# A change to a kernel

A Trainium2 kernel in raw Bass. Each change is traced through the code before it is run; then its result is given, and at the end why.

## The inputs

The reference program's inputs, by name, type and shape:

~~~text
x: float32 [8, 512, 256]
cond_256: float32 [8, 64]
cond_64: float32 [8, 64]
L0_cond_input_basis: float32 [64, 256]
L0_cond_mode_to_rank: float32 [64, 64]
L0_cond_output_basis: float32 [64, 256]
L0_ffn_router_w: float32 [256, 8]
L0_ffn_w1: float32 [8, 256, 512]
L0_ffn_w2: float32 [8, 512, 256]
L1_cond_q_right: float32 [4, 64]
L1_cond_spectral_gate: float32 [1, 1, 1, 64]
L1_ffn_wqkv: float32 [2, 256, 1536]
L1_ffn_q_scale: float32 [2, 64]
L1_ffn_k_scale: float32 [2, 64]
L1_ffn_wo: float32 [2, 512, 256]
L1_ffn_ln_g: float32 [2, 256]
L1_ffn_ln_b: float32 [2, 256]
L1_ffn_w1: float32 [2, 256, 1364]
L1_ffn_b1: float32 [2, 1364]
L1_ffn_w2: float32 [2, 682, 256]
L1_ffn_b2: float32 [2, 256]
~~~

## The kernel

This version passes the check below. Parts that the changes do not touch are left out, as marked.

~~~python
from contextlib import ExitStack
import concourse.bass as bass
from concourse import mybir
from concourse.alu_op_type import AluOpType as ALU
import numpy as np
F32 = mybir.dt.float32
BF16 = mybir.dt.bfloat16
U32 = mybir.dt.uint32
ACT = mybir.ActivationFunctionType
AX = mybir.AxisListType
P = 128
B, T, D = 8, 512, 256
DC = D // P
NW = T // P
K = 64
# ... lines 16 to 24 left out
N_MADE = 19
L = 2
H, DH = 8, 64
# ... lines 28 to 33 left out
LN_EPS = 1e-5
# ... lines 35 to 48 left out
        def st(kind, g=None, w=w):
# ... lines 50 to 61 left out
        return dict(kind=kind, s=s, l=l, **kw)
# ... lines 63 to 88 left out
def number(steps, c):
    out = []
    for st in steps:
        st = dict(st)
        kind, s = st["kind"], st["s"]
        st["use"] = c.take("use", USES.get(kind, 0))
        if kind in ("qkv", "rope", "norm", "turn", "turn_o"):
            st["win"] = c.take("win_" + kind, 1)
        if kind in ("score", "turn_p", "pv"):
# ... lines 98 to 103 left out
        for what in ("qkv", "turn", "turn_o", "wo", "gate", "value", "load"):
            st[what + "_use"] = c.n.get("last_" + what)
        st["x_use"] = c.n.get(f"last_x{s}")
        if kind in USES:
            c.n["last_" + kind] = st["use"] + USES[kind] - 1
        if kind in ("rotate", "down"):
# ... lines 110 to 112 left out
def schedule():
# ... lines 114 to 126 left out
    for what in ("turn", "turn_o"):
        assert c.n["last_" + what] - start["last_" + what] == per["use"]
    last = number(front([]) + section((1, 1), None, ffn_steps(0, 1) + out_steps(0))
                  + [x for x in ffn_steps(1, 1) if x] + out_steps(1), Counter(start))
    return first, body, last, per
def build(nc, x, cond_256, cond_64, L0_cond_input_basis, L0_cond_mode_to_rank, L0_cond_output_basis,
# ... lines 133 to 135 left out
    first, body, last, per = schedule()
# ... lines 137 to 139 left out
    assert per["pick"] == LOADS
    assert USE % NP == 0 and WIN % 4 == 0 and GRP % 4 == 0
    ITER = B // 2
    slots_x = nc.dram_tensor("slots_x", [SLOTS, XW], F32, kind="Internal").ap()
    slots_y = nc.dram_tensor("slots_y", [TILES * P, D], F32, kind="Internal").ap()
    SY = slots_y.rearrange("(t p) d -> t p d", p=P)
    x1 = nc.dram_tensor("x_after_moe", [B, P, NW, D], F32, kind="Internal").ap()
    with ExitStack() as whole:
# ... lines 148 to 151 left out
        sb, _, sem = scope(whole)
        ident = sb("ident", [P, P])
        mean_w = sb("mean_w", [P, P])
        ident_bf = sb("ident_bf", [P, P], BF16)
        mask = sb("mask", [P, 2, 2, 2 * P], BF16)
        tabs = sb("tabs", [P, L, 4, NW, DH])
        rot = sb("rot", [P, DC, D])
        wqkv = sb("wqkv", [P, L, DC, 3 * INNER])
        wo = sb("wo", [P, L, IC, D])
        w1 = sb("w1", [P, L, DC, 2 * HID])
        w2 = sb("w2", [P, L, NJ, D])
        lng = sb("lng", [P, L, DC])
        b1 = sb("b1", [P, L, 2, NJ])
        b2 = sb("b2", [P, L, DC])
        consts = sb("consts", [P, 4])
# ... lines 167 to 169 left out
        x1tok = sb("x1tok", [P, NW, D])
# ... lines 171 to 176 left out
        w2m = sb_e("w2m", [P, E, FC, D])
        tile_row = sb_e("tile_row", [1, TILES], U32)
        tile_expert = sb_e("tile_expert", [1, TILES], U32)
        with ExitStack() as st:
            sb, ps, sem = scope(st)
            rw = sb("rw", [P, DC, E])
            lnb = sb("lnb", [P, L, DC])
            b1raw = sb("b1raw", [P, L, 2, NJ])
            basis = sb("basis", [K, D])
# ... lines 186 to 188 left out
            outb = sb("outb", [K, D + E])
            outbT = sb("outbT", [P, DC, K])
            c256 = sb("c256", [P, B])
# ... lines 192 to 198 left out
            pace = sb("pace", [P, 10])
            prod = sb("prod", [K, K])
            srow = sb("srow", [K, 1])
            qr = sb("qr", [P, 4])
            nql = sb("nql", [P, 4])
            nqr = sb("nqr", [P, 4])
# ... lines 205 to 211 stand in the diff
            cterm = sb("cterm", [P, 4, 4])
            rtab = sb("rtab", [P, 4, NW, DH])
            sc = sb("sc", [P, L, 4, DH])
            iota_i = sb("iota_i", [P, E + 1], mybir.dt.int32)
            region_i = sb("region_i", [P, E + 1], mybir.dt.int32)
            lim_i = sb("lim_i", [P, T * B // P], mybir.dt.int32)
# ... lines 218 to 223 left out
            ones = sb("ones", [P, P])
            ones_bf = sb("ones_bf", [P, P], BF16)
            zero = sb("zero", [P, XW])
            xin = [sb(f"xin{i}", [P, NW, D]) for i in range(2)]
# ... lines 228 to 230 left out
            xo = [sb(f"xo{i}", [P, 2, NW, XW]) for i in range(2)]
            lg = sb("lg", [P, NW, E])
            m8 = sb("m8", [P, NW, 8])
            i8 = sb("i8", [P, NW, 8], U32)
            i8f = sb("i8f", [P, NW, 2])
            gap = sb("gap", [P, NW])
            eg = sb("eg", [P, NW])
            den = sb("den", [P, NW])
# ... lines 239 to 258 left out
            xb = ps("xb", [P, NW, 512])
            tb = [ps(f"tb{i}", [P, 512]) for i in range(2)]
            pb = ps("pb", [P, 512])
            rk = ps("rk", [P, 512])
            lnb_b = xb[:, 0, :]
            basis_in = sem("basis_in")
            ffn_w1_in = sem("ffn_w1_in")
            small_in = sem("small_in")
# ... lines 267 to 272 stand in the diff
            x_copied = sem("x_copied")
            proj_full = sem("proj_full_r")
            projT_done = sem("projT_done")
            hid_full = sem("hid_full")
            hidT_done = sem("hidT_done")
            hits_ready = sem("hits_ready")
# ... lines 279 to 284 left out
            passed = sem("passed")
            totals = sem("totals")
            pads_ready = sem("pads_ready")
            padded = sem("padded")
            lnb_full = sem("lnb_full")
            chain = sem("chain")
# ... lines 291 to 297 stand in the diff
                    n = [0]
                    def small_load(dst, src, eng=sp):
                        eng.dma_start(dst, src, allow_slow_non_contiguous=True).then_inc(small_in, 16)
                        n[0] += 1
                    sp.dma_start(raw[:, :], L0_cond_mode_to_rank).then_inc(basis_in, 16)
                    sp.dma_start(basis[:, :], L0_cond_input_basis).then_inc(basis_in, 16)
                    sp.dma_start(outb[:, 0:D], L0_cond_output_basis).then_inc(basis_in, 16)
                    for half in range(2):
                        small_load(c256[half * K:(half + 1) * K, :], cond_256.rearrange("b k -> k b"))
                        small_load(qr[half * K:(half + 1) * K, :], L1_cond_q_right.rearrange("q k -> k q"))
                        small_load(gate[half * K:(half + 1) * K, :],
# ... lines 309 to 311 left out
                    small_load(rtab[:, :, :, :], rotary.rearrange("k (w p) d -> p k w d", p=P))
                    for l in range(L):
                        for kind, src in ((0, L1_ffn_q_scale), (2, L1_ffn_k_scale)):
                            small_load(sc[:, l, kind, :], src[l].partition_broadcast(P))
                            small_load(sc[:, l, kind + 1, 0:DH // 2],
                                       src[l, DH // 2:DH].partition_broadcast(P))
                            small_load(sc[:, l, kind + 1, DH // 2:DH],
                                       src[l, 0:DH // 2].partition_broadcast(P))
# ... lines 320 to 322 left out
                    assert n[0] == N_SMALL, n[0]
                    for par in range(2):
                        sp.dma_start(xin[par][:, :, :], XROW[par]).then_inc(x_in[par], 16)
                    for l in range(L):
# ... lines 327 to 333 left out
                    for l in range(L):
# ... lines 335 to 352 left out
                    sp.wait_ge(layer_weights, 16 * 4 * L)
                @block.gpsimd
                def _(pool):
                    pool.memset(ident[:, :], 0.0).then_inc(made, 1)
                    pool.memset(ones[:, :], 1.0).then_inc(made, 1)
                    pool.memset(below[:, :], 0.0).then_inc(made, 1)
                    pool.memset(mask[:, :, :, :], 0.0).then_inc(made, 1)
                    pool.memset(earlier[:, :], 1.0).then_inc(made, 1)
                    pool.memset(ones_bf[:, :], 1.0).then_inc(made, 1)
                    pool.memset(zero[:, :], 0.0).then_inc(made, 1)
                    pool.iota(iota_i[:, :], [[1, E + 1]], base=0, channel_multiplier=0).then_inc(made, 1)
                    pool.iota(region_i[:, :], [[REGION, E + 1]], base=0, channel_multiplier=0).then_inc(made, 1)
                    pool.iota(lim_i[:, :], [[P, T * B // P]], base=0, channel_multiplier=0).then_inc(made, 1)
                    pool.iota(off_i[:, :], [[P, TILES]], base=0, channel_multiplier=0).then_inc(made, 1)
                    pool.iota(spare_idx[:, :], [[P, SPARE]], base=E * REGION, channel_multiplier=1).then_inc(made, 1)
                    pool.wait_ge(made, 12)
                    pool.affine_select(out=earlier[:, :], in_=earlier[:, :], compare_op=ALU.is_gt, fill=0.0,
                                       base=0, pattern=[[1, P]], channel_multiplier=-1).then_inc(made, 1)
                    pool.affine_select(out=ident[:, :], in_=ident[:, :], compare_op=ALU.not_equal, fill=1.0,
                                       base=0, pattern=[[-1, P]], channel_multiplier=1).then_inc(made, 1)
                    pool.affine_select(out=below[:, :], in_=below[:, :], compare_op=ALU.is_ge, fill=-1.0,
                                       base=0, pattern=[[1, K]], channel_multiplier=-1).then_inc(made, 1)
                    for par in range(2):
                        cur = mask[:, par, :, par * P:(par + 1) * P]
                        prev = mask[:, par, :, (1 - par) * P:(2 - par) * P]
                        pool.affine_select(out=cur, in_=cur, compare_op=ALU.is_ge, fill=MASKED, base=0,
                                           pattern=[[0, 2], [-1, P]], channel_multiplier=1).then_inc(made, 1)
                        pool.affine_select(out=prev, in_=prev, compare_op=ALU.is_ge, fill=MASKED, base=0,
                                           pattern=[[0, 2], [1, P]], channel_multiplier=-1).then_inc(made, 1)
                    def scatter(n, par):
                        pool.wait_ge(slot_ready, n + 2)
                        pool.wait_ge(xo_copied, n + 2)
                        pool.wait_ge(passed, n + 1)
                        pool.tensor_tensor(pace[:, 8:9], pace[:, 6:7], pace[:, 7:8], ALU.add).then_inc(passed, 1)
                        for k in range(2):
                            for w in range(NW):
                                g = k * NW + w
                                pool.indirect_dma_start(
                                    out=slots_x, out_offset=bass.IndirectOffsetOnAxis(ap=idx[par][:, g:g + 1], axis=0),
                                    in_=xo[par][:, k, w, :], in_offset=None).then_inc(scattered[par], 16)
                    for n in range(SPARE):
# ... lines 394 to 399 stand in the diff
                            scatter(i * 2 + par, par)
                    for s in scattered:
                        pool.wait_ge(s, 16 * G * (B // 2) + 16 * SPARE // 2)
                @block.tensor
                def _(pe):
                    pe.wait_ge(basis_in, 16 * 3)
                    pe.wait_ge(made, N_MADE)
# ... lines 407 to 411 left out
                    done(pe.transpose(pb[0:K, 0:K], raw[:, :], ident[0:K, 0:K]))
                    for c in range(DC):
                        pe.transpose(tb[0][:, c * K:(c + 1) * K], outb[:, c * P:(c + 1) * P], ident[0:K, 0:K])
                    for c in range(DC):
                        mm = pe.transpose(tb[1][:, c * K:(c + 1) * K], basis[:, c * P:(c + 1) * P], ident[0:K, 0:K])
                    done(mm)
                    assert n[0] == 3
                    def turn_x(par, n):
                        pe.wait_ge(x_in[par], n * 16 + 16)
                        for c in range(DC):
                            for w in range(NW):
                                mm = pe.transpose(tb[c][:, w * P:(w + 1) * P], xin[par][:, w, c * P:(c + 1) * P],
                                                  ident[:, :])
                            mm.then_inc(x_full, 1)
                    shifts_of = [(l, side, j) for l in range(L) for side in range(2) for j in range(NJ)]
# ... lines 427 to 432 left out
                    for k in range(K):
                        pe.wait_ge(v_prep, 3 + 3 * k)
                        pe.matmul(rk[0:K, k:K + k + 1], ident[0:K, k:k + 1].to_broadcast([K, K]), aug[:, k:K + k + 1],
# ... lines 436 to 438 left out
                        if k == K // 2 - 1:
                            pe.wait_ge(small_in, 16 * N_SMALL)
                            pe.wait_ge(ffn_w1_in, 16 * L)
# ... lines 442 to 446 left out
                    pe.wait_ge(v_prep, base)
                    pe.transpose(rk[0:K, 0:K], aug[:, K:2 * K], ident[0:K, 0:K]).then_inc(pe_prep, 1)
                    pe.wait_ge(v_prep, base + 1)
                    pe.matmul(pb[0:K, 0:K], rawT[:, :], UT[:, :], start=True, stop=True).then_inc(pe_prep, 1)
                    pe.wait_ge(v_prep, base + 3)
                    pe.matmul(rk[0:K, 0:1], prod[:, :], ones[0:K, 0:1], start=True, stop=True).then_inc(pe_prep, 1)
                    pe.wait_ge(small_in, 16 * N_SMALL)
# ... lines 454 to 456 left out
                    def rank(b):
# ... lines 458 to 461 left out
                        pe.matmul(out_, ones_bf[:, :], hits_before[:, :].unsqueeze(1).to_broadcast([P, G, E]),
# ... lines 463 to 468 left out
                    def sequence(i, par, last):
# ... lines 470 to 474 left out
                        if not last:
# ... lines 476 to 481 left out
                        for w in range(NW):
                            mm = pe.matmul(xb[:, w, 0:D + E], hidT[:, w * P:(w + 1) * P], outb[:, :],
                                           start=True, stop=True)
                        mm.then_inc(xo_full, 1)
                    pe.wait_ge(v_prep, base + 11)
# ... lines 487 to 496 left out
                def _(v):
                    n = [0]
                    def step(ins):
                        n[0] += 1
                        ins.then_inc(v_prep, 1)
                        v.wait_ge(v_prep, n[0])
                    v.wait_ge(made, N_MADE)
# ... lines 504 to 507 left out
                    v.tensor_copy(aug[:, K:2 * K], ident[0:K, 0:K])
                    step(v.tensor_scalar(prod[:, :], ident[0:K, 0:K], 1e-4, None, ALU.mult))
                    step(v.tensor_tensor(aug[:, 0:K], rk[0:K, 0:K], prod[:, :], ALU.add))
                    v.memset(mtr[:, K:P], 0.0)
                    for k, (s, n_) in enumerate(((xo_copied, 1), (passed, 1))):
                        v.memset(pace[:, k:k + 1], 0.0).then_inc(s, n_)
# ... lines 514 to 517 left out
                    step(v.memset(small[:, :], 0.0))
                    for k in range(K):
                        step(v.tensor_scalar(small[:, 1:2], aug[:, k:k + 1], below[:, k:k + 1], None, ALU.mult))
# ... lines 521 to 523 left out
                        step(v.tensor_scalar(row[:, live], rk[0:K, live], small[:, 1:2], None, ALU.mult))
                        step(v.scalar_tensor_tensor(aug[:, live], row[:, live], small[:, 0:1], aug[:, live],
                                                    ALU.mult, ALU.add))
                    v.wait_ge(lnb_full, 1)
                    v.wait_ge(small_b, 16 * 4 * L)
                    full_j = NJ - 1
                    pmv = lnb_b[:, 0:2 * L * NJ].rearrange("p (l s j) -> p l s j", l=L, s=2)
                    v.tensor_tensor(b1[:, :, :, 0:full_j], pmv[:, :, :, 0:full_j], b1raw[:, :, :, 0:full_j], ALU.add)
                    v.tensor_tensor(b1[0:HJ[-1], :, :, full_j:NJ], pmv[0:HJ[-1], :, :, full_j:NJ],
                                    b1raw[0:HJ[-1], :, :, full_j:NJ], ALU.add)
                    v.wait_ge(pe_prep, 3 + K + 1)
                    step(v.tensor_copy(UT[:, :], rk[0:K, 0:K]))
                    v.wait_ge(pe_prep, 3 + K + 2)
                    step(v.tensor_copy(mtr[:, 0:K], pb[0:K, 0:K]))
# ... lines 538 to 544 stand in the diff
                    v.wait_ge(pe_prep, 3 + K + 3)
                    step(v.tensor_scalar(small[:, 7:8], rk[0:K, 0:1], 0.0, 2.0, ALU.is_ge, ALU.mult))
                    step(v.tensor_scalar(small[:, 8:9], small[:, 7:8], -1.0, small[:, 6:7], ALU.add, ALU.mult))
                    step(v.tensor_scalar(srow[:, :], small[:, 8:9], small[:, 4:5], None, ALU.mult))
                    v.wait_ge(pe_prep, 3 + K + 4)
                    step(v.tensor_copy(outb[:, D:D + E], pb[0:K, 0:E]))
                    v.tensor_copy(iota8[:, 0:E], iota_i[:, 0:E])
                    for dst, src in ((region, region_i), (limit, lim_i),
                                     (offset, off_i)):
                        v.tensor_copy(dst[:, :], src[:, :])
# ... lines 555 to 557 left out
                    def link(b, ins):
                        m[0] += 1
                        ins.then_inc(chain, 1)
                        v.wait_ge(chain, b * CH + m[0])
                    def place(b, par):
                        v.wait_ge(rank_full, b + 1)
                        mine = hits[:, bass.ds(b, 1), :, :].rearrange("p o g e -> p (o g) e")
                        link(b, v.tensor_tensor(cand[:, :, :], rk[:, 0:G * E].rearrange("p (g e) -> p g e", g=G),
                                                region[:, 0:E].unsqueeze(1).to_broadcast([P, G, E]), ALU.add))
                        v.tensor_tensor(cand[:, :, :], cand[:, :, :], mine, ALU.mult)
                        link(b, v.tensor_reduce(hit_sum[:, :], mine.rearrange("p g e -> p e g"), AX.X, ALU.add))
                        link(b, v.tensor_reduce(slot_now[:, :], cand[:, :, :], AX.X, ALU.add))
                        v.tensor_tensor(hits_before[:, :], hits_before[:, :], hit_sum[:, :], ALU.add)
                        v.tensor_copy(slot[:, bass.ds(b, 1), :].rearrange("p o g -> p (o g)"), slot_now[:, :])
                        v.tensor_copy(idx[1 - par][:, :], slot_now[:, :]).then_inc(slot_ready, 1)
                    with v.Fori(0, B // 2) as i:
                        for par in range(2):
# ... lines 575 to 577 left out
                            v.tensor_scalar(projT[:, :], pb[0:K, :], c256[0:K, bass.ds(b, 1)], None, ALU.mult
# ... lines 579 to 584 left out
                            v.tensor_copy(lg[:, :, :], xb[:, :, D:D + E]).then_inc(lg_taken, 1)
                            v.wait_ge(lg_taken, b + 1)
                            v.memset(pace[:, 9:10], 0.0)
                            for w in range(NW):
                                last = v.max(m8[:, w, :], lg[:, w, :])
                            link(b, last)
                            v.tensor_tensor(gap[:, :], m8[:, :, 1], m8[:, :, 0], ALU.subtract).then_inc(gap_done, 1)
                            for w in range(NW):
                                last = v.max_index(i8[:, w, :], m8[:, w, :], lg[:, w, :])
                            link(b, last)
                            link(b, v.tensor_copy(i8f[:, :, :], i8[:, :, 0:2]))
                            for k in range(2):
                                last = v.tensor_tensor(
                                    hits[:, bass.ds(b + 1, 1), k * NW:(k + 1) * NW, :].rearrange("p o g e -> p (o g) e"),
                                    iota8[:, 0:E].unsqueeze(1).to_broadcast([P, NW, E]),
                                    i8f[:, :, k:k + 1].to_broadcast([P, NW, E]), ALU.is_equal)
                            last.then_inc(hits_ready, 1)
                            v.wait_ge(exp_done, b + 1)
                            link(b, v.tensor_scalar(den[:, :], eg[:, :], 1.0, 2.0, ALU.add, ALU.mult))
                            link(b, v.reciprocal(den[:, :], den[:, :]))
                            v.wait_ge(scattered[par], i * 16 * G + 16 * SPARE // 2)
                            v.tensor_copy(xo[par][:, 0, :, D], den[:, :])
                            link(b, v.tensor_tensor(xo[par][:, 1, :, D], eg[:, :], den[:, :], ALU.mult))
                            v.wait_ge(xo_copied, b + 2)
                            v.tensor_copy(xo[par][:, 1, :, 0:D], xo[par][:, 0, :, 0:D])
                            assert m[0] == CH, m[0]
# ... lines 611 to 614 left out
                    v.tensor_tensor(pad_start[:, :], count[0:1, :], region[0:1, 0:E], ALU.add).then_inc(pads_ready, 1)
                    link(B, v.tensor_tensor(over[:, :, :], count[:, :].unsqueeze(2).to_broadcast([P, E, T * B // P]),
                                            limit[:, :].unsqueeze(1).to_broadcast([P, E, T * B // P]), ALU.is_gt))
                    link(B, v.tensor_reduce(tiles[:, 0:E], over[:, :, :], AX.X, ALU.add))
                    link(B, v.tensor_copy(end[:, 0:1], tiles[:, 0:1]))
                    for e in range(1, E):
                        link(B, v.tensor_tensor(end[:, e:e + 1], end[:, e - 1:e], tiles[:, e:e + 1], ALU.add))
                    v.memset(begin[:, 0:1], 0.0)
                    link(B, v.tensor_copy(begin[:, 1:E + 1], end[:, 0:E]))
                    link(B, v.tensor_scalar(end[:, :], begin[:, :], float(P), None, ALU.mult))
                    link(B, v.tensor_tensor(shift[:, :], region[:, :], end[:, :], ALU.subtract))
                    tt_ = [1, TILES, E + 1]
                    link(B, v.tensor_tensor(tile_a[:, :, :], offset[0:1, :].unsqueeze(2).to_broadcast(tt_),
                                            end[0:1, :].unsqueeze(1).to_broadcast(tt_), ALU.is_ge))
                    link(B, v.tensor_tensor(tile_b[:, :, 0:E], tile_a[:, :, 0:E], tile_a[:, :, 1:E + 1], ALU.subtract))
                    link(B, v.tensor_copy(tile_b[:, :, E:E + 1], tile_a[:, :, E:E + 1]))
                    link(B, v.tensor_tensor(tile_a[:, :, :], tile_b[:, :, :],
                                            iota8[0:1, :].unsqueeze(1).to_broadcast(tt_), ALU.mult))
                    link(B, v.tensor_reduce(tile_f[:, :], tile_a[:, :, :], AX.X, ALU.add))
                    link(B, v.tensor_copy(tile_expert[:, :], tile_f[:, :]))
                    link(B, v.tensor_tensor(tile_a[:, :, :], tile_b[:, :, :],
                                            shift[0:1, :].unsqueeze(1).to_broadcast(tt_), ALU.mult))
                    link(B, v.tensor_reduce(tile_f[:, :], tile_a[:, :, :], AX.X, ALU.add))
                    v.tensor_tensor(tile_row[:, :], tile_f[:, :], offset[0:1, :], ALU.add)
                    link(B, v.tensor_tensor(
                        cand_all[:, :, :], hits[:, 1:B + 1, :, :].rearrange("p b g e -> p (b g) e"),
                        shift[:, 0:E].unsqueeze(1).to_broadcast([P, B * G, E]), ALU.mult))
# ... lines 642 to 697 stand in the diff
                        for side in range(2):
                            f = side * HID
                            full_j = (NJ - 1) * P
                            a.dma_start(b1raw[:, l, side, 0:NJ - 1],
                                        L1_ffn_b1[l, f:f + full_j].rearrange("(j p) -> p j", p=P),
                                        allow_slow_non_contiguous=True).then_inc(small_b, 16)
# ... lines 704 to 711 left out
                    def sequence(i, par, last):
                        b = i * 2 + par
                        if not last:
                            copy_x(b + 1)
                        a.wait_ge(lg_taken, b + 1)
                        a.wait_ge(scattered[par], i * 16 * G + 16 * SPARE // 2)
# ... lines 718 to 738 stand in the diff
            xt = [sb(f"xt{i}", [P, XW]) for i in range(NB)]
            xs = [sb(f"xs{i}", [P, DC, P]) for i in range(2)]
            tanh = [sb(f"tanh{i}", [P, F]) for i in range(2)]
            hp = [sb(f"hp{i}", [P, F]) for i in range(2)]
            hT = [sb(f"hT{i}", [P, FC, P]) for i in range(2)]
            yt = [sb(f"yt{i}", [P, D]) for i in range(NB)]
# ... lines 745 to 766 left out
            with nc.Block() as block:
                @block.sync
                def _(sp):
# ... lines 770 to 776 left out
                    def one(t, k, i, left):
                        sp.wait_ge(y_copied, t + 3)
                        sp.dma_start(SY[t], yt[k][:, :]).then_inc(y_stored[k], 16)
                        if left > NB:
# ... lines 781 to 785 left out
                def _(pe):
                    def turn_x(t, k, n):
                        pe.wait_ge(tile_in[k], n * 16 + 16)
                        for c in range(DC):
                            mm = pe.transpose(xb[k % 2][:, c, :], xt[k][:, c * P:(c + 1) * P], ident[:, :])
# ... lines 791 to 800 left out
                    def one(t, k, i, left):
                        if left > 2:
                            turn_x(t + 2, (k + 2) % NB, i + (k + 2) // NB)
                        pe.wait_ge(hp_ready, t + 1)
                        for j in range(FC):
                            mm = pe.transpose(tb[k % 2][:, j, :], hp[k % 2][:, j * P:(j + 1) * P], ident[:, :])
                        mm.then_inc(t_full, 1)
                        if left > 1:
# ... lines 809 to 814 left out
                        for j in range(FC):
                            mm = pe.matmul(yb[k % 2][:, 0:D], hT[k % 2][:, j, :],
# ... lines 817 to 825 left out
                def _(v):
# ... lines 827 to 829 left out
                    def silu(t, k):
                        v.wait_ge(tanh_done, t + 1)
                        v.scalar_tensor_tensor(hp[k % 2][:, :], tanh[k % 2][:, :], 1.0, ub[k % 2][:, :],
                                               ALU.add, ALU.mult).then_inc(hp_ready, 1)
                    def one(t, k, i, left):
                        if left > 1:
# ... lines 836 to 838 left out
                        v.tensor_scalar(yt[k][:, :], yb[k % 2][:, 0:D], xt[k][:, D:D + 1], None, ALU.mult
# ... lines 840 to 843 left out
                def _(a):
# ... lines 845 to 848 left out
                    def act(t, k):
                        a.wait_ge(u_full, t + 1)
                        a.activation(tanh[k % 2][:, :], ub[k % 2][:, :], ACT.Tanh, scale=0.5).then_inc(tanh_done, 1)
# ... lines 852 to 863 left out
        with ExitStack() as st:
# ... lines 865 to 874 left out
            ss = sb("ssum", [P, 2 * H])
# ... lines 876 to 898 left out
            sc = [ps(f"sc{i}", [P, 2, 2 * P]) for i in range(2)]
# ... lines 900 to 957 left out
            with nc.Block() as block:
                @block.sync
                def _(sp):
# ... lines 961 to 964 left out
                    def one(st, i, last_out=False, fetch_first=False):
                        if st["kind"] == "pick" and st["k"] == TOP - 1:
                            n = i * 2 + st["pick"]
                            sp.wait_ge(picked[TOP - 1], at(st["pick"], i, LOADS, 16 * NW, 16 * NW))
# ... lines 969 to 1130 left out
                def _(a):
                    a.preload_act_table_set("natural_log_exp_and_others")
                    def one(st, i):
                        kind, s, u = st["kind"], st["s"], st["use"]
                        l, w = st.get("l"), st.get("w")
                        if kind in ("load", "rotate"):
                            for c in range(DC):
                                o = wait_full(a, u + c, i)
                                dst = x1T[:, c, :] if kind == "load" else xT[s][:, c, 1:T + 1]
                                a.copy(dst, o[:, :]).then_inc(proj_taken[(u + c) % NP], 1)
                        elif kind == "qkv":
                            wait(a, parts_ready, at(st["win"], i, WIN, 2, -2))
                            for k in range(3):
# ... lines 1144 to 1146 left out
                                dst = raw[:, st["win"] % 2, k, :] if k < 2 else vv[:, st["win"] % 4, :]
                                a.copy(dst, o[:, :]).then_inc(proj_taken[(u + k) % NP], 1)
                        elif kind == "norm":
                            win = st["win"]
                            a.wait_ge(floored, at(win, i, WIN, 1, 1))
                            a.activation(lns[:, :], ss[:, :], ACT.Ln, scale=LN_SHIFT).then_inc(logged, 1)
# ... lines 1153 to 1155 left out
                        elif kind == "turn":
                            wait(a, s_full, at(st["win"], i, WIN, 4))
                            for k in range(2):
                                o = wait_full(a, u + k, i)
                                dst = kT[:, :, st["win"] % 2, :] if k else qT[:, :, :]
                                a.copy(dst, o[:, :].rearrange("p (c t) -> p c t", c=IC)
                                       ).then_inc(proj_taken[(u + k) % NP], 1)
                        elif kind == "score":
# ... lines 1164 to 1167 left out
                            for hh in range(2):
                                head = head_of(st["g"], hh)
                                ins = a.activation(prob[:, g % 4, hh, 0:n], sc[g % 2][:, hh, 0:n], ACT.Exp,
                                                   bias=nm[:, g % 4, hh:hh + 1],
                                                   accum_out=rs[:, st["win"] % 2, head:head + 1])
                            ins.then_inc(exp_done, 1)
# ... lines 1174 to 1183 left out
                        elif kind == "var":
                            o = wait_full(a, u, i)
                            a.activation(lnv[:, :], o[:, :], ACT.Ln, bias=consts[:, 0:1]).then_inc(proj_taken[u % NP], 1)
                            wait_taken(a, u, i)
                            a.activation(rstd[:, :], lnv[:, :], ACT.Exp, scale=-0.5).then_inc(rstd_ready, 1)
# ... lines 1189 to 1201 left out
                def _(pool):
                    for s in range(2):
                        ins = pool.memset(xT[s][:, :, 0:1], 0.0)
                    ins.then_inc(edge, 1)
# ... lines 1206 to 1208 left out
                    def one(st, i):
                        kind = st["kind"]
                        if kind == "pick":
                            n, k = st["pick"], st["k"]
                            if k == 0:
                                pool.wait_ge(loaded, at(n, i, LOADS, 16, 16))
                                pool.tensor_tensor(rows[:, :], y_row[:, bass.ds(i * LOADS + n, 1), :].rearrange(
                                    "p o g -> p (o g)"), no_rows[:, :], ALU.add).then_inc(rows_ready, 1)
                                pool.wait_ge(rows_ready, at(n, i, LOADS, 1, 1))
                            else:
                                pool.wait_ge(picked[k - 1], at(n, i, LOADS, 16 * NW, 16 * NW))
                            pool.wait_ge(passed, at(n, i, LOADS, 2, k + 1))
                            pool.tensor_tensor(pace[:, 0:1], pace[:, 1:2], pace[:, 1:2], ALU.add).then_inc(passed, 1)
                            for w in range(NW):
                                g = k * NW + w
                                pool.indirect_dma_start(
                                    out=x1tok[:, w, :], out_offset=None, in_=slots_y,
                                    in_offset=bass.IndirectOffsetOnAxis(ap=rows[:, g:g + 1], axis=0),
                                    compute_op=ALU.add).then_inc(picked[k], 16)
# ... lines 1228 to 1254 left out
                def _(v):
                    v.memset(outt[:, :, :], 0.0).then_inc(saved, 16)
                    def one(st, i):
                        kind, s, u = st["kind"], st["s"], st["use"]
                        l, w = st.get("l"), st.get("w")
                        if kind == "rope":
                            win = st["win"]
                            wait(v, rope_done, at(win, i, WIN, 2))
                            for k in range(2):
# ... lines 1264 to 1268 left out
                                for half in range(2):
                                    d0, s0 = half * DH // 2, (1 - half) * DH // 2
                                    t = tabs[:, l, 2 * k + 1, w, d0:d0 + DH // 2].unsqueeze(1).to_broadcast([P, H, DH // 2])
                                    ins = v.tensor_tensor(sw[:, :, d0:d0 + DH // 2], src[:, :, s0:s0 + DH // 2], t,
                                                          ALU.mult)
                                ins.then_inc(parts_ready, 1)
                        elif kind == "norm":
# ... lines 1276 to 1280 left out
                            v.tensor_scalar(ss[:, :], ss[:, :], NORM_FLOOR, None, ALU.max).then_inc(floored, 1)
# ... lines 1282 to 1299 left out
                        elif kind == "wo":
                            o = wait_full(v, u, i)
                            x_ = xT[s][:, st["c"], 1:T + 1]
                            v.tensor_tensor(x_, o[:, :], x_, ALU.add).then_inc(proj_taken[u % NP], 1)
                        elif kind == "mean":
                            o = wait_full(v, u, i)
                            for c in range(DC):
                                ins = v.tensor_tensor(xc[:, c, :], xs(s, c), o[:, :], ALU.subtract)
                            ins.then_inc(proj_taken[u % NP], 1)
# ... lines 1309 to 1313 left out
                        elif kind == "value":
# ... lines 1315 to 1318 left out
                            v.scalar_tensor_tensor(hid[0:HJ[j], j, :], o[0:HJ[j], :], b1[0:HJ[j], l, 0, j:j + 1],
                                                   gb[0:HJ[j], j, :], ALU.add, ALU.mult).then_inc(proj_taken[u % NP], 1)
# ... lines 1321 to 1334 left out
def rotary_tables():
    f = np.float32
    half = np.arange(0, DH, 2, dtype=f)
# ... lines 1338 to 1341 left out
    base = ((half + f(0.4 * DH)) / f(1.4 * DH)).astype(f)
    power = ((t - f(T // 2)) / f(64.0)).astype(f)
    scale = np.power(base[None, :], power[:, None]).astype(f)
    scale = np.concatenate([scale, scale], axis=-1)
# ... lines 1346 to 1368 left out
~~~

## The check

Each version is built for the chip and then run in the instruction-level simulator with its race detector on. The run must end, and the outputs must be finite and agree with the reference within bounds. A version can fail by a data race, a semaphore race, a deadlock, NaN or inf, wrong values, a read of memory that it has not written, or a refusal by the build. The simulator fills memory that was never written with NaN and refuses most reads of bytes that still belong to an earlier tile.

## Change 1, to the kernel above

~~~diff
--- before.py
+++ after.py
@@ -205,7 +205,7 @@
             ql = sb("ql", [P, 4])
             gate = sb("gate", [P, 1])
             ss = sb("ss", [P, 8])
-            sq8 = sb("sq8", [P, B])
+            sq8 = sb("sq8", [P, 2, B])
             Lm = sb("Lm", [P, 4, 4])
             Rm = sb("Rm", [P, 4, 4])
             coef = sb("coef", [P, 4, 4])
@@ -267,6 +267,7 @@
             made = sem("made")
             pe_prep = sem("pe_prep")
             v_prep = sem("v_prep")
+            p_prep = sem("p_prep")
             a_prep = sem("a_prep")
             x_in = [sem(f"x_in{i}") for i in range(2)]
             x_full = sem("x_full")
@@ -291,7 +292,7 @@
             exp_done = sem("exp_done_a")
             gap_done = sem("gap_done")
             N_SMALL = 24
-            PREP_QN = 3 + 3 * K + 16
+            PREP_QN = 5
             with nc.Block() as block:
                 @block.sync
                 def _(sp):
@@ -394,6 +395,64 @@
                         pool.indirect_dma_start(
                             out=slots_x, out_offset=bass.IndirectOffsetOnAxis(ap=spare_idx[:, n:n + 1], axis=0),
                             in_=zero[:, :], in_offset=None).then_inc(scattered[n % 2], 16)
+                    n = [0]
+                    def pool_step(ins):
+                        n[0] += 1
+                        ins.then_inc(p_prep, 1)
+                        pool.wait_ge(p_prep, n[0])
+                    pool.wait_ge(small_in, 16 * N_SMALL)
+                    pool.tensor_scalar(mean_w[:, :], ones[:, :], 1.0 / D, None, ALU.mult)
+                    pool.tensor_copy(ident_bf[:, :], ident[:, :])
+                    for k, val in enumerate((LN_EPS, 10 * float(np.log(2.0)), 1e-8, 0.0)):
+                        pool.memset(consts[:, k:k + 1], val)
+                    pool.tensor_tensor(sq8[:, 0, :], c256[:, :], c256[:, :], ALU.mult)
+                    pool.memset(sq8[:, 1, 4:8], 0.0)
+                    pool_step(pool.tensor_tensor(sq8[:, 1, 0:4], qr[:, :], qr[:, :], ALU.mult))
+                    for n_ in (4, 2):
+                        pool_step(pool.tensor_tensor(sq8[:, :, 0:n_], sq8[:, :, 0:n_], sq8[:, :, n_:2 * n_], ALU.add))
+                    pool_step(pool.tensor_tensor(ss[:, 0:2], sq8[:, :, 0], sq8[:, :, 1], ALU.add))
+                    pool_step(pool.tensor_scalar(ss[:, 0:2], ss[:, 0:2], 1e-8, None, ALU.add))
+                    QN = n[0]
+                    pool.wait_ge(a_prep, 2)
+                    pool_step(pool.tensor_tensor(ss[:, 4:6], ss[:, 2:4], ss[:, 2:4], ALU.mult))
+                    pool_step(pool.tensor_tensor(ss[:, 4:6], ss[:, 4:6], ss[:, 0:2], ALU.mult))
+                    pool_step(pool.tensor_scalar(ss[:, 4:6], ss[:, 4:6], -0.5, 1.5, ALU.mult, ALU.add))
+                    pool_step(pool.tensor_tensor(ss[:, 6:8], ss[:, 4:6], ss[:, 2:4], ALU.mult))
+                    pool_step(pool.tensor_scalar(ql[:, :], c256[:, 0:4], ss[:, 6:7], None, ALU.mult))
+                    pool_step(pool.tensor_scalar(qr[:, :], qr[:, :], ss[:, 7:8], gate[:, 0:1], ALU.mult, ALU.mult))
+                    pool_step(pool.tensor_scalar(nql[:, :], ql[:, :], -1.0, None, ALU.mult))
+                    pool_step(pool.tensor_scalar(nqr[:, :], qr[:, :], -1.0, None, ALU.mult))
+                    W_, X_, Y_, Z_ = 0, 1, 2, 3
+                    left = [[(1, W_), (-1, X_), (-1, Y_), (-1, Z_)], [(1, X_), (1, W_), (-1, Z_), (1, Y_)],
+                            [(1, Y_), (1, Z_), (1, W_), (-1, X_)], [(1, Z_), (-1, Y_), (1, X_), (1, W_)]]
+                    right = [[(1, W_), (-1, X_), (-1, Y_), (-1, Z_)], [(1, X_), (1, W_), (1, Z_), (-1, Y_)],
+                             [(1, Y_), (-1, Z_), (1, W_), (1, X_)], [(1, Z_), (1, Y_), (-1, X_), (1, W_)]]
+                    for o in range(4):
+                        for m in range(4):
+                            s_, q_ = left[o][m]
+                            pool.tensor_copy(Lm[:, m, o:o + 1], (ql if s_ > 0 else nql)[:, q_:q_ + 1])
+                            s_, q_ = right[o][m]
+                            s_ = s_ if q_ == W_ else -s_
+                            last = pool.tensor_copy(Rm[:, o, m:m + 1], (qr if s_ > 0 else nqr)[:, q_:q_ + 1])
+                    pool_step(last)
+                    for m in range(4):
+                        dst = coef if m == 0 else cterm
+                        pool_step(pool.tensor_tensor(dst[:, :, :], Lm[:, m, :].unsqueeze(2).to_broadcast([P, 4, 4]),
+                                             Rm[:, m, :].unsqueeze(1).to_broadcast([P, 4, 4]), ALU.mult))
+                        if m:
+                            pool_step(pool.tensor_tensor(coef[:, :, :], coef[:, :, :], cterm[:, :, :], ALU.add))
+                    for c in range(DC):
+                        for half in range(2):
+                            p0 = half * K
+                            for o in range(4):
+                                pool.tensor_scalar(rot[p0:p0 + K, c, o * K:(o + 1) * K], ident[p0:p0 + K, p0:p0 + K],
+                                                coef[p0:p0 + K, o, 2 * c + half:2 * c + half + 1], None, ALU.mult)
+                    for l in range(L):
+                        for kind in range(4):
+                            last = pool.tensor_tensor(tabs[:, l, kind, :, :], rtab[:, kind, :, :],
+                                                   sc[:, l, kind, :].unsqueeze(1).to_broadcast([P, NW, DH]), ALU.mult)
+                    pool_step(last)
+                    assert QN == PREP_QN, QN
                     pool.wait_ge(v_prep, 3)
                     with pool.Fori(0, B // 2) as i:
                         for par in range(2):
@@ -538,7 +597,7 @@
                     step(v.tensor_tensor(prod[:, :], mtr[:, 0:K], raw[:, :], ALU.mult))
                     step(v.tensor_tensor(row[:, 0:K], aug[:, 0:K], ident[0:K, 0:K], ALU.mult))
                     step(v.tensor_reduce(small[:, 2:3], row[:, 0:K], AX.X, ALU.add))
-                    v.wait_ge(a_prep, 2)
+                    v.wait_ge(a_prep, 4)
                     step(v.tensor_scalar(small[:, 5:6], small[:, 4:5], small[:, 4:5], small[:, 2:3],
                                          ALU.mult, ALU.mult))
                     step(v.tensor_scalar(small[:, 6:7], small[:, 5:6], -0.5, 1.5, ALU.mult, ALU.add))
@@ -642,56 +701,6 @@
                     link(B, v.tensor_reduce(shifts[:, :], cand_all[:, :, :], AX.X, ALU.add))
                     v.tensor_tensor(y_row[:, :, :], slot[:, 1:B + 1, :],
                                     shifts[:, :].rearrange("p (b g) -> p b g", b=B), ALU.subtract)
-                    v.tensor_scalar(mean_w[:, :], ones[:, :], 1.0 / D, None, ALU.mult)
-                    v.tensor_copy(ident_bf[:, :], ident[:, :])
-                    for k, val in enumerate((LN_EPS, 10 * float(np.log(2.0)), 1e-8, 0.0)):
-                        v.memset(consts[:, k:k + 1], val)
-                    step(v.tensor_tensor(sq8[:, :], c256[:, :], c256[:, :], ALU.mult))
-                    step(v.tensor_reduce(ss[:, 0:1], sq8[:, :], AX.X, ALU.add))
-                    step(v.tensor_tensor(sq8[:, 0:4], qr[:, :], qr[:, :], ALU.mult))
-                    step(v.tensor_reduce(ss[:, 1:2], sq8[:, 0:4], AX.X, ALU.add))
-                    step(v.tensor_scalar(ss[:, 0:2], ss[:, 0:2], 1e-8, None, ALU.add))
-                    QN = n[0]
-                    v.wait_ge(a_prep, 4)
-                    step(v.tensor_tensor(ss[:, 4:6], ss[:, 2:4], ss[:, 2:4], ALU.mult))
-                    step(v.tensor_tensor(ss[:, 4:6], ss[:, 4:6], ss[:, 0:2], ALU.mult))
-                    step(v.tensor_scalar(ss[:, 4:6], ss[:, 4:6], -0.5, 1.5, ALU.mult, ALU.add))
-                    step(v.tensor_tensor(ss[:, 6:8], ss[:, 4:6], ss[:, 2:4], ALU.mult))
-                    step(v.tensor_scalar(ql[:, :], c256[:, 0:4], ss[:, 6:7], None, ALU.mult))
-                    step(v.tensor_scalar(qr[:, :], qr[:, :], ss[:, 7:8], gate[:, 0:1], ALU.mult, ALU.mult))
-                    step(v.tensor_scalar(nql[:, :], ql[:, :], -1.0, None, ALU.mult))
-                    step(v.tensor_scalar(nqr[:, :], qr[:, :], -1.0, None, ALU.mult))
-                    W_, X_, Y_, Z_ = 0, 1, 2, 3
-                    left = [[(1, W_), (-1, X_), (-1, Y_), (-1, Z_)], [(1, X_), (1, W_), (-1, Z_), (1, Y_)],
-                            [(1, Y_), (1, Z_), (1, W_), (-1, X_)], [(1, Z_), (-1, Y_), (1, X_), (1, W_)]]
-                    right = [[(1, W_), (-1, X_), (-1, Y_), (-1, Z_)], [(1, X_), (1, W_), (1, Z_), (-1, Y_)],
-                             [(1, Y_), (-1, Z_), (1, W_), (1, X_)], [(1, Z_), (1, Y_), (-1, X_), (1, W_)]]
-                    for o in range(4):
-                        for m in range(4):
-                            s_, q_ = left[o][m]
-                            v.tensor_copy(Lm[:, m, o:o + 1], (ql if s_ > 0 else nql)[:, q_:q_ + 1])
-                            s_, q_ = right[o][m]
-                            s_ = s_ if q_ == W_ else -s_
-                            last = v.tensor_copy(Rm[:, o, m:m + 1], (qr if s_ > 0 else nqr)[:, q_:q_ + 1])
-                    step(last)
-                    for m in range(4):
-                        dst = coef if m == 0 else cterm
-                        step(v.tensor_tensor(dst[:, :, :], Lm[:, m, :].unsqueeze(2).to_broadcast([P, 4, 4]),
-                                             Rm[:, m, :].unsqueeze(1).to_broadcast([P, 4, 4]), ALU.mult))
-                        if m:
-                            step(v.tensor_tensor(coef[:, :, :], coef[:, :, :], cterm[:, :, :], ALU.add))
-                    for c in range(DC):
-                        for half in range(2):
-                            p0 = half * K
-                            for o in range(4):
-                                v.tensor_scalar(rot[p0:p0 + K, c, o * K:(o + 1) * K], ident[p0:p0 + K, p0:p0 + K],
-                                                coef[p0:p0 + K, o, 2 * c + half:2 * c + half + 1], None, ALU.mult)
-                    for l in range(L):
-                        for kind in range(4):
-                            last = v.tensor_tensor(tabs[:, l, kind, :, :], rtab[:, kind, :, :],
-                                                   sc[:, l, kind, :].unsqueeze(1).to_broadcast([P, NW, DH]), ALU.mult)
-                    step(last)
-                    assert QN == PREP_QN, QN
                 @block.scalar
                 def _(a):
                     for l in range(L):
@@ -718,21 +727,21 @@
                         a.copy(xo[par][:, 0, :, 0:D], xb[:, :, 0:D]).then_inc(xo_copied, 1)
                         a.wait_ge(gap_done, b + 1)
                         a.activation(eg[:, :], gap[:, :], ACT.Exp).then_inc(exp_done, 1)
+                    a.wait_ge(p_prep, PREP_QN)
+                    a.activation(ss[:, 2:4], ss[:, 0:2], ACT.Ln).then_inc(a_prep, 1)
+                    a.wait_ge(a_prep, 1)
+                    a.activation(ss[:, 2:4], ss[:, 2:4], ACT.Exp, scale=-0.5).then_inc(a_prep, 1)
                     copy_x(0)
                     base = 3 + 3 * K
                     a.wait_ge(v_prep, base + 5)
                     a.activation(small[:, 3:4], small[:, 2:3], ACT.Ln).then_inc(a_prep, 1)
-                    a.wait_ge(a_prep, 1)
+                    a.wait_ge(a_prep, 3)
                     a.activation(small[:, 4:5], small[:, 3:4], ACT.Exp, scale=-0.5).then_inc(a_prep, 1)
                     with a.Fori(0, B // 2 - 1) as i:
                         for par in range(2):
                             sequence(i, par, False)
                     sequence(B // 2 - 1, 0, False)
                     sequence(B // 2 - 1, 1, True)
-                    a.wait_ge(v_prep, PREP_QN)
-                    a.activation(ss[:, 2:4], ss[:, 0:2], ACT.Ln).then_inc(a_prep, 1)
-                    a.wait_ge(a_prep, 3)
-                    a.activation(ss[:, 2:4], ss[:, 2:4], ACT.Exp, scale=-0.5).then_inc(a_prep, 1)
         with ExitStack() as st:
             sb, ps, sem = scope(st)
             NB = 6
~~~

### Trace

1. The hunks, in order.
   - `sq8` grows from `[P, B]` to `[P, 2, B]`, 32 more bytes per partition.
   - A new semaphore `p_prep` is added.
   - `PREP_QN` becomes 5.
   - Pool gains the quaternion, `rot`, `tabs`, `mean_w`, `ident_bf` and `consts` work, placed after the spare scatters and before `pool.wait_ge(v_prep, 3)`.
   - Vector's wait before `small[:, 5:6]` goes from `a_prep` 2 to 4.
   - Vector loses the block that moved.
   - Scalar runs the two `ss` activations before `copy_x(0)`, and its `small` pair now waits for `a_prep` 3.

2. Count for `p_prep`. The `qr` square is step 1. The loop over `(4, 2)` gives steps 2 and 3. The sum into `ss[:, 0:2]` is step 4 and the `1e-8` add is step 5. `QN` is 5, so the assertion holds. Only Pool increments `p_prep`, and each increment is waited for before the next. Scalar's wait for 5 therefore has one meaning.

3. Arithmetic of the tree. Row 0 of `sq8` holds eight squares. Row 1 holds four squares and `pool.memset(sq8[:, 1, 4:8], 0.0)`. With `n_ = 4`, columns 0:4 add 4:8. With `n_ = 2`, columns 0:2 add 2:4. The last sum adds columns 0 and 1. Both results match the removed reduces up to rounding, and every element read has been written. The memset and the row 0 product are ahead of the first step on the same in-order queue, and the first wait follows them.

4. `a_prep` values. The `ss` Ln gives 1 and Scalar waits for 1. The `ss` Exp gives 2 and Pool waits for 2. The `small` Ln gives 3 and Scalar waits for 3. The `small` Exp gives 4 and Vector waits for 4. All increments come from Scalar in that order. Pool's threshold 2 is first reached by the Exp that writes `ss[:, 2:4]`, and Vector's threshold 4 by the Exp that writes `small[:, 4:5]`. The numbers agree.

5. Is there a cycle? Scalar waits for `p_prep` 5. Pool reaches it after `made` 12 (its own increments) and `small_in` 384. The printed small loads come from sync, with no wait printed before them. Pool then waits for `a_prep` 2, which Scalar supplies without needing Vector. Vector needs `a_prep` 4, which needs `v_prep` base + 5, posted before that wait. Pool's later `v_prep` 3 wait is met by Vector's early steps. TensorE's first `turn_x` work does not hold Pool up. No cycle appears in the printed lines.

6. Operands on Pool. Every moved operand printed is an SBUF tensor, among them `ones`, `ident`, `c256`, `qr`, `ss`, `Lm`, `Rm`, `coef`, `rot`, `rtab`, `sc`, `tabs`. The Trainium skill's GPSIMD page excludes PSUM only, and none is touched. The reduces over the free dimension were replaced by adds. Nothing crosses partitions: `rot[p0:p0 + K]` reads `ident` and `coef` at the same `p0`, 0 or 64.

7. Dependencies inside the moved block.
   - The `ss`, `ql`, `qr`, `nql` and `nqr` chain has a wait after every instruction.
   - The 32 copies into `Lm` and `Rm` read those finished values. `pool_step(last)` waits for the last copy before the products.
   - For m = 0, `coef` is written and waited for. For m = 1, 2 and 3, `cterm` is written and waited for, then added and waited for.
   - The 16 `rot` writes and the 8 `tabs` writes are disjoint, and the final step closes them.
   - `c256` is only read by Vector's `projT` line, so the two engines share a read and nothing more.

8. Inputs from before the block. DMA inputs `c256`, `qr`, `gate`, `rtab` and `sc` are covered by `pool.wait_ge(small_in, 16 * N_SMALL)`, which demands the full total. `ones` is one of the twelve initial instructions, covered by `pool.wait_ge(made, 12)`. `ident` is different, because its last writer is the later `affine_select`.

9. Trace for `ident`. Twelve instructions raise `made` to 12, and Pool waits for 12. Then come `earlier` (13), `ident` (14), `below` (15) and four mask selects (16 to 19), making `N_MADE` = 19. Next come the `SPARE` indirect DMAs and the `small_in` wait. The second new instruction is `pool.tensor_copy(ident_bf[:, :], ident[:, :])`. Does any wait on Pool between the select and the copy require `made` of 14 or more? No printed one does. `small_in` counts loads that, as printed, depend on nothing Pool made.

10. Could queue order close it? The skill's GPSIMD page says completion of an instruction gates what waits on its semaphore and does not hold back the next Pool instruction. Its stale-read case is for partitions another core wrote. Here each core reads the partitions it wrote, so silicon may well be safe. A detector that orders accesses by semaphores still sees a write and a read of `ident` with nothing between them. The kernel itself guards this pattern on Pool: `pool.wait_ge(made, 12)` stands between the memset of `ident` and the select that rewrites the same partitions, and `scatter` waits for `passed` before rewriting its own `pace[:, 8:9]`. The old Vector copy had `v.wait_ge(made, N_MADE)` ahead of it; that wait did not travel with the block.

11. The later `ident` reads in the `rot` lines come after many `pool_step` waits. These wait for the completion of instructions queued behind the select, so only the `ident_bf` copy is exposed. `mean_w` is safe through `ones`.

12. Removed end block. `mean_w`, `ident_bf`, `consts`, `rot` and `tabs` were last written at the end of this Block, so their printed readers are in later scopes, behind the Block's end. The final Vector steps raised `v_prep` beyond every printed wait, so removing them starves none. Lines 407 to 411 and 427 to 432 are left out and are not used here.

13. Weighing. Counts, arithmetic, legality and progress all close. The unclosed place is `ident`, written by `affine_select` number 14 and read by the new `ident_bf` copy with no wait for it on Pool. It does not depend on timing as far as semaphore order goes. The doubt is whether the checker accepts Pool's program order for accesses within the same partitions; the guards in the kernel suggest it does not. The forecast is a data race on `ident`.

Verdict before the run: it fails with a data race (chance of passing: 30 in 100).

### Result

The version failed with a data race.

~~~text
RaceCondition: Single-core race (core 0)
READ(ident) without proper synchronization with prior op WRITE(ident) which is Pool instruction #19, but this READ is only synchronized with Pool instructions through #17.
Prior Instruction I-269 :  PL TensorScalarAffineSelect out=[dt.float32@ident_set:[[128, 128], [1, 128]]] in=[R[Pool_val_1065353216_270], dt.float32@ident_set:[[128, 128], [1, 128]]] base=0 pattern=[[-1, 128]] channel_multiplier=1 compare_op=AluOpType.not_equal fill_value=nan  update:S[made]++1
Current Instruction I-313 :  PL TensorCopy out=[dt.bfloat16@ident_bf_set:[[128, 128], [1, 128]]] in=[dt.float32@ident_set:[[128, 128], [1, 128]]] 
~~~

## Trying a fix

Step 9 found this fault. The message's WRITE, Pool instruction #19 (I-269), is the `affine_select` on `ident`; its READ, I-313, is the `ident_bf` copy, synchronized only through #17. The repair can supply a Pool wait for `made` of at least 14; `N_MADE` covers every select.

~~~diff
--- before.py
+++ after.py
@@ -402,4 +402,5 @@
                         pool.wait_ge(p_prep, n[0])
                     pool.wait_ge(small_in, 16 * N_SMALL)
+                    pool.wait_ge(made, N_MADE)
                     pool.tensor_scalar(mean_w[:, :], ones[:, :], 1.0 / D, None, ALU.mult)
                     pool.tensor_copy(ident_bf[:, :], ident[:, :])
~~~

The new wait asks for 19, and Pool has by then issued exactly 12 + 3 + 4 increments of `made`, so it is satisfiable and covers the select before either the copy or the `rot` lines read `ident`. No count or allocation changes. The remaining risk is a second fault behind the first, in the moved chain or in a left-out line that uses `a_prep` or `ss`. The printed waits there agree, so a pass is likely. Chance of passing: 87 in 100.

The patched version failed with a data race.

~~~text
RaceCondition: Serialization hazard (Pool instruction with Q7 core 4 reading SBUF partitions 64-79 then Pool instruction with Q7 core 0 reading SBUF partitions 64-79): the earlier instruction completes at semaphore $126 >= 64 and engine Pool has only waited for $126 >= 0 when the current instruction issues; two Q7 cores both reading, or both writing, the same 16 SBUF partitions at the same time can corrupt data and hang the Pool engine (seen on trn2 hardware). Make the Pool engine wait for the earlier instruction's completion before it issues the current one.
Earlier instruction:
[cut]
~~~

### A second try, on top of the first

The `ident` race is gone; a hazard it hid now shows. The message is cut before the instructions. `$126` completes at 64 but has been waited for only to 0. Within the new block every `p_prep` step is waited for, and `p_prep` ends at 22. That makes `$126` likely one of `scattered`, raised by 16 by the spare scatters. Those read all partitions, so core 4 reads 64-79. A `rot` line with `p0` 64 starts there, so core 0 reads them. The change put `rot` on Pool behind unawaited scatters. The same slip follows: nothing separates the `rot` writes from the full `tabs` products. The repair waits for both `scattered` totals before `rot`, where the core mapping first shifts, and makes the last `rot` line a step.

~~~diff
--- before.py
+++ after.py
@@ -443,10 +443,13 @@
                         if m:
                             pool_step(pool.tensor_tensor(coef[:, :, :], coef[:, :, :], cterm[:, :, :], ALU.add))
+                    for s in scattered:
+                        pool.wait_ge(s, 16 * SPARE // 2)
                     for c in range(DC):
                         for half in range(2):
                             p0 = half * K
                             for o in range(4):
-                                pool.tensor_scalar(rot[p0:p0 + K, c, o * K:(o + 1) * K], ident[p0:p0 + K, p0:p0 + K],
+                                last = pool.tensor_scalar(rot[p0:p0 + K, c, o * K:(o + 1) * K], ident[p0:p0 + K, p0:p0 + K],
                                                 coef[p0:p0 + K, o, 2 * c + half:2 * c + half + 1], None, ALU.mult)
+                    pool_step(last)
                     for l in range(L):
                         for kind in range(4):
~~~

Both totals are reached by the spare scatters alone, and the token scatters that raise them further are issued after the new waits, so no deadlock arises there. The `rot` lines with equal `p0` use the same cores, and those with different `p0` touch disjoint partitions. The extra step comes after `QN`, so `PREP_QN` stays 5. The doubt is the reading of `$126`, since the message is cut, and anything a further hidden fault may show. Chance of passing: 86 in 100.

The patched version passed the check.

The run confirms that the two `scattered` waits and the extra `pool_step(last)`, with the wait on `made`, suffice for the checker; the patched version was not run on a chip. The second message is cut before its instructions, so that they are a spare scatter and a `rot` line is inferred from the count of 64 and the partitions, and the pass agrees with it. The patch cures both faults. It gives up the overlap of the spare scatters with the `rot` and `tabs` work. Neither the `scattered` waits nor the extra `pool_step(last)` was tested alone. The `scattered` waits could also stand ahead of the whole moved block.

## Why change 1 failed

The rule that decides the first fault comes from its message: Pool program order does not count as synchronization. Before the change the copy sat on Vector behind `v.wait_ge(made, N_MADE)`.

For this pair only the checker objects. Both operands start at partition 0 and span 128 partitions, so each Q7 core reads what it wrote itself. The Trainium skill's "GPSIMD Engine Reference" puts the stale read on partitions that a different core wrote.

The second fault has another rule. In a Pool compute instruction the cores are counted from the operand's start partition, so an operand that starts at 64 moves the work to other cores. Two cores must not both read, or both write, the same 16 partitions at once; this hazard is real on trn2. Before the change the `rot` and `tabs` lines ran on Vector, which has no Q7 cores.

The trace in hindsight. The forecast was right about the first fault. Step 9 decided it. The recount holds: 12 + 7 = 19 increments, `small_in` 384, `QN` 5, 32 copies, 16 `rot` writes and 8 `tabs` writes. Steps 10 and 13 inferred from the kernel's own guards that the checker does not accept Pool's program order, and the first message settles that it does not.

Step 13 said that legality closes and named `ident` as the unclosed place; a second one stood behind it. Step 6 noted `p0` 0 or 64 and asked whether data crosses partitions, but not which core serves them. Step 7 found the `rot` and `tabs` writes disjoint, which is true of bytes and says nothing of cores.

Step 11's claim that only the `ident_bf` copy is exposed concerns `ident`, and rests on the `pool_step` waits ahead of the `rot` lines. The patched version does not test it, because its wait on `made` stands ahead of the copy and of the later reads alike.

To carry over. When a block moves to another engine, list the waits that stood ahead of it on the old engine, and find for each input's last writer a wait on the new one. On Pool this includes a buffer that Pool itself wrote, such as `ident` rewritten after the wait for `made` 12. On Pool, also compare each start partition with those of the earlier Pool instructions whose completion has not been waited for, indirect DMAs included and however far back they stand.
